# A change to a kernel

A Trainium2 kernel in raw Bass. Each change is traced through the code before it is run; then its result is given, and at the end why.

## The inputs

The reference program's inputs, by name, type and shape:

~~~text
L0_attn_x: float32 [16, 512, 128]
L0_attn_Wq: float32 [128, 128]
L0_attn_bq: float32 [128]
L0_attn_Wk: float32 [128, 128]
L0_attn_bk: float32 [128]
L0_attn_Wv: float32 [128, 128]
L0_attn_bv: float32 [128]
L0_attn_Wo: float32 [128, 128]
L0_attn_norm_w: float32 [8]
L0_ffn_in_proj_w: float32 [384, 128]
L0_ffn_in_proj_b: float32 [384]
L0_ffn_out_proj_w: float32 [128, 128]
L0_ffn_out_proj_b: float32 [128]
L0_ffn_ln1_g: float32 [128]
L0_ffn_ln1_b: float32 [128]
L0_ffn_ln2_g: float32 [128]
L0_ffn_ln2_b: float32 [128]
L0_ffn_wg: float32 [128, 8]
L0_ffn_w1: float32 [8, 128, 512]
L0_ffn_b1: float32 [8, 512]
L0_ffn_w2: float32 [8, 512, 128]
L0_ffn_b2: float32 [8, 128]
~~~

## The kernel

This version passes the check below. Parts that the changes do not touch are left out, as marked.

~~~python
from contextlib import ExitStack
import numpy as np
import concourse.bass as bass
from concourse import mybir
ALU = mybir.AluOpType
ACT = mybir.ActivationFunctionType
F32 = mybir.dt.float32
U32 = mybir.dt.uint32
BF16 = mybir.dt.bfloat16
AX = mybir.AxisListType.X
P = 128
D = 128
LB, NS = 16, 512
# ... lines 14 to 21 left out
E, FF = 8, 512
CAP = LB * NS // E
# ... lines 24 to 26 left out
class Batch:
    def __init__(self, i, off):
        self.i, self.off = i, off
    def next(self, n=1):
        return Batch(self.i, self.off + n)
    def prev(self):
        return Batch(self.i, self.off - 1)
    @property
    def number(self):
        return self.i * 2 + self.off
    @property
    def parity(self):
        return self.off % 2
class Signal:
    def __init__(self, sem, per):
        self.sem, self.per = sem, per
    def by(self, b, n=None):
# ... lines 44 to 59 left out
def packs(sb, t):
    parts, loads = {}, []
    for pack, rows in PACKS.items():
        size = sum(int(np.prod(shape)) for _, shape in rows)
        whole = sb("pack_" + pack, [P, size])
        src = t["pack_" + pack]
        loads.append((whole[:], src.rearrange("(a n) -> a n", a=1).broadcast_to([P, size]) if pack == "wide" else src))
        at = 0
        for name, shape in rows:
            n = int(np.prod(shape))
            view = whole[:, at:at + n]
            if len(shape) == 2:
                view = view.rearrange("p (a b) -> p a b", a=shape[0])
            if len(shape) == 3:
                view = view.rearrange("p (a b c) -> p a b c", a=shape[0], b=shape[1])
            parts[name] = view
            at += n
    return parts, loads
def build(nc, t):
    t = dict(t)
    for name, shape in (("disp", (E * CAP, D)), ("ye", (E * CAP, D)), ("park", (LB, NS, D))):
        t[name] = nc.dram_tensor(name + "_scratch", shape, F32, kind="Internal").ap()
    ctx = ExitStack()
    with ctx:
        def sb(name, shape, dt=F32):
            return ctx.enter_context(nc.sbuf_tensor(name, shape, dt))
        def sem(name):
            return ctx.enter_context(nc.semaphore(name))
        bank = [ctx.enter_context(nc.psum_tensor(f"bank{i}", [P, 512], F32)) for i in range(8)]
        loaded, loads = packs(sb, t)
        ident = loaded["ident"]
        wqkvT = loaded["wqkvT"]
        woT = loaded["woT"]
        ipT = loaded["ipT"]
        opT = loaded["opT"]
        mc = sb("mc", [P, E, 2, D])
        wg = loaded["wg"]
        bqkv = loaded["bqkv"]
        bcol = loaded["bcol"]
        pbcol = sb("pbcol", [P, 1])
        ln = loaded["ln"]
        nw = loaded["norm_w"]
        trig = loaded["trig"]
        b1T = loaded["b1T"]
        rope = sb("rope", [P, 2, TT, DA])
        featw = loaded["featw"]
        jmask = loaded["jmask"]
        blockmask = loaded["blockmask"]
        upper = sb("upper", [P, P], BF16)
        ones = sb("ones", [P, P], BF16)
        first = loaded["first"]
        mhalf = sb("mhalf", [P, TT])
        lneps = sb("lneps", [P, TT])
        b2m = sb("b2m", [TT * E, D + TT])
        eps = sb("eps", [P, 1])
        carry = sb("carry", [P, E])
        everything, lasting = locals(), ctx
        ctx = early = ExitStack()
        with early:
            everything["sb"] = lambda name, shape, dt=F32: early.enter_context(nc.sbuf_tensor(name, shape, dt))
            everything["sem"] = lambda name: lasting.enter_context(nc.semaphore(name))
            soft = softmax_attention(nc, t, bank, everything)
            prep = preparation(nc, t, bank, everything)
        everything["sb"] = lambda name, shape, dt=F32: lasting.enter_context(nc.sbuf_tensor(name, shape, dt))
        squared = squared_attention_and_experts(nc, t, bank, everything)
        program(nc, lasting.enter_context(nc.Block()), prep, soft, squared)
def program(nc, block, prep, soft, squared):
    GATED, SCATTERED, EXPERTS, FINALS = squared.GATED, squared.SCATTERED, squared.EXPERTS, squared.FINALS
    b0 = Batch(0, 0)
    turns = [Batch(0, o) for o in range(NB)]
    s13, s14, s15 = (Batch(0, o) for o in range(NB - 3, NB))
    @block.tensor
    def _(pe):
        prep.first_in(pe)
        soft.zeros_in(pe)
        prep.pe_column()
        soft.pe_step(Batch(0, -3))
        soft.pe_step(Batch(0, -2))
        soft.pe_step(Batch(0, -1))
        prep.rest_in(pe)
        for o in range(NB - 3):
            if 2 <= o < 2 + E:
                prep.expert_read(pe, o - 2)
            soft.pe_step(Batch(0, o))
            if 1 <= o < 1 + E:
                prep.pe_expert(o - 1)
        soft.pe_step(s13)
        soft.q_bank_free(pe)
        soft.k_bank_free(pe)
        squared.pe_xT(b0)
        soft.scores(s15)
        soft.v_bank_free(pe)
        squared.pe_qkv(b0, 0)
        soft.values(s14)
        soft.s_bank_free(pe)
        squared.pe_qkv(b0, 1)
        squared.pe_qkv(b0, 2)
        soft.output(s14)
        squared.pe_qkv(b0, 3)
        soft.pe_step(s15)
        prep.tables_in(pe)
        squared.pe_turn_q(b0)
        squared.pe_turn_k(b0)
        squared.scores_zeroed(pe)
        squared.pe_scores(b0, 0, 0)
        squared.pe_scores(b0, 0, 1)
        squared.pe_state(b0, 0)
        squared.pe_scores(b0, 1, 0)
        soft.banks_free(pe)
        for b in turns:
            squared.pe_body(b)
    @block.sync
    def _(sp):
        soft.load(Batch(0, 0))
        soft.load(Batch(0, 1))
# ... lines 175 to 185 stand in the diff
        for o in range(NB - 6, NB):
            soft.store(Batch(0, o))
        soft.all_stored()
        squared.load_tokens(0)
        for b in turns:
            squared.sp_body(b)
        squared.sp_tail()
        squared.all_stored()
    @block.scalar
    def _(act):
        prep.act_loads()
        act.preload_act_table_set("natural_log_exp_and_others")
        prep.first_in(act)
        soft.zeros_in(act)
        for o in range(-3, NB - 3):
            soft.act_step(Batch(0, o))
        squared.zeros_in(act)
        soft.act_step(s13)
        squared.act_xT(b0)
        soft.act_step(s14)
        squared.act_square_qk(b0)
        soft.copy_o(s15)
        squared.act_rsqrt(b0)
        soft.norm1(s14)
        soft.norm1(s15)
        squared.act_double(b0)
        squared.act_qT(b0)
        squared.act_kT(b0)
        squared.act_vm(b0, 0)
        squared.act_vm(b0, 2)
        soft.front_free(act)
        squared.act_square(b0, 0, 0)
        squared.act_square(b0, 0, 1)
        squared.act_square(b0, 1, 0)
        soft.memory_free(act)
        for b in turns:
            squared.act_body(b)
    @block.gpsimd
    def _(pool):
        zero = pool.to_reg(0.0)
        prep.pool_fill()
        soft.pool_zero()
        soft.zeros_in(pool)
        soft.pool_step(Batch(0, -3))
        soft.pool_step(Batch(0, -2))
        squared.pool_zero()
        soft.pool_step(Batch(0, -1))
        prep.rest_in(pool)
        for o in range(NB - 3):
            soft.pool_step(Batch(0, o))
        squared.pool_rstd(b0)
        soft.pool_step(s13)
        soft.pool_step(s14)
        soft.norm_scale1(s14)
        squared.pool_newton(b0)
        soft.norm_scale1(s15)
        prep.tables_in(pool)
        squared.pool_xxn(b0)
        squared.pool_res(b0)
        squared.pool_rstd(Batch(0, 1))
        soft.front_free(pool)
        squared.pool_mask(b0, 0, 0, zero)
        squared.pool_mask(b0, 0, 1, zero)
        soft.memory_free(pool)
        prep.disp_cleared(pool)
        for b in turns:
            squared.pool_body(b, zero)
        squared.pool_tail()
    @block.vector
    def _(dve):
        soft.zeros_in(dve)
        prep.first_in(dve)
        soft.dve_step(Batch(0, -3))
        prep.dve_column()
        soft.dve_step(Batch(0, -2))
        soft.dve_step(Batch(0, -1))
        prep.rest_in(dve)
        prep.dve_tables()
        for o in range(NB - 3):
            if 2 <= o < 2 + E:
                soft.dve_step(Batch(0, o), lambda: prep.dve_expert(o - 2))
            else:
                soft.dve_step(Batch(0, o))
        squared.dve_stats(b0)
        soft.dve_step(s13)
        squared.dve_xn(b0)
        soft.dve_step(s14)
        for c in range(TT):
            squared.dve_qkv(b0, c)
        soft.dve_step(s15)
        squared.dve_ms(b0)
        squared.dve_zero_scores()
        prep.tables_in(dve)
        soft.norm_stats1(s15)
        soft.gain(s14, dve)
        squared.dve_qn(b0)
        soft.shift(s14, dve)
        squared.dve_swap(b0)
        squared.dve_cos(b0)
        soft.gain(s15, dve)
        soft.shift(s15, dve)
        squared.dve_rope(b0)
        squared.dve_qm(b0)
        squared.dve_stats(Batch(0, 1))
        soft.front_free(dve)
        squared.dve_fq(b0, 1)
        squared.dve_fk(b0, 0)
        squared.dve_xn(Batch(0, 1))
        squared.dve_fk(b0, 1)
        soft.memory_free(dve)
        for b in turns:
            squared.dve_body(b)
        squared.dve_tail()
def preparation(nc, t, bank, m):
    ident, opT, mc, rope, nw, b2m, trig, b1T = (m[k] for k in ("ident", "opT", "mc", "rope", "nw", "b2m", "trig", "b1T"))
    sp, pe, act, pool, dve = nc.sync, nc.tensor, nc.scalar, nc.gpsimd, nc.vector
    FC = FF // P
    sb, sem = m["sb"], m["sem"]
    w1T = sb("w1T", [P, E, FC, D])
# ... lines 305 to 311 stand in the diff
    rest += [(m["upper"][:], t["c_upper"]), (b2m[:], t["b2m"])]
    def act_loads():
# ... lines 314 to 329 stand in the diff
        eng.wait_ge(rest_loaded, 16 * len(rest))
    def pool_fill():
        nc.gpsimd.memset(zeros[:], 0.0).then_inc(zeros_set, 1)
        nc.gpsimd.memset(m["mhalf"][:], -0.5)
        nc.gpsimd.memset(m["lneps"][:], LN_EPS)
        nc.gpsimd.memset(m["ones"][:], 1.0)
        nc.gpsimd.memset(m["eps"][:], RMS_EPS)
        nc.gpsimd.memset(m["carry"][:], 0.0)
    def pe_column():
        nc.tensor.matmul(B_PB[:, 0:1], opT[:], m["bcol"][:, 2:3], start=True, stop=True).then_inc(pb_full, 1)
    def dve_column():
        dve.wait_ge(pb_full, 1)
# ... lines 342 to 349 stand in the diff
            nc.tensor.matmul(B_M[:, D:2 * D], b1T[:, e, c:c + 1].broadcast_to([P, P]), w2[:, e, c, :], start=(c == 0), stop=False)
        nc.tensor.matmul(B_M[:, D:2 * D], ident[0:TT * E, e:e + 1].broadcast_to([TT * E, P]), b2m[:, 0:D],
                         start=False, stop=True).then_inc(m_full, 1)
    def expert_read(eng, e):
        eng.wait_ge(m_read, e + 1)
    def dve_expert(e):
        dve.wait_ge(m_full, e + 1)
        nc.vector.tensor_copy(mc[:, e].rearrange("p a d -> p (a d)"), B_M[:, 0:2 * D]).then_inc(m_read, 1)
    def dve_tables():
        for c in range(TT):
            nc.vector.tensor_tensor(rope[:, 0, c, :], trig[:, 0, c, :], nw[:], ALU.mult).then_inc(rope_ready, 1)
            for h in range(2):
                nc.vector.tensor_tensor(rope[:, 1, c, h::2], trig[:, 1, c, h::2], nw[:, 1 - h::2], ALU.mult).then_inc(rope_ready, 1)
    def tables_in(eng):
        eng.wait_ge(rope_ready, 3 * TT)
# ... lines 365 to 371 stand in the diff
    phase.rest_in = rest_in
    phase.pool_fill = pool_fill
    phase.pe_column = pe_column
    phase.dve_column = dve_column
    phase.pe_expert = pe_expert
    phase.expert_read = expert_read
    phase.dve_expert = dve_expert
    phase.dve_tables = dve_tables
    phase.tables_in = tables_in
    return phase
def softmax_attention(nc, t, bank, m):
    ident, ipT, opT, bcol, pbcol, ln, mhalf, lneps, blockmask = (
        m[k] for k in ("ident", "ipT", "opT", "bcol", "pbcol", "ln", "mhalf", "lneps", "blockmask"))
    x, y1_dram = t["x"], t["y1"]
    sb, sem = m["sb"], m["sem"]
    sp, pe, act, pool, dve = nc.sync, nc.tensor, nc.scalar, nc.gpsimd, nc.vector
    def sig(name, per=1):
        return Signal(sem(name), per)
    two = range(2)
    xs = [sb(f"xs{i}", [P, TT, D]) for i in two]
    stats = sb("stats", [P, TT, 6])
    mv = sb("mv", [P, TT, 2])
    rstd = sb("rstd", [P, TT])
    mr = sb("mr", [P, TT])
    nb = sb("nb", [P, TT])
    xn = sb("xn", [P, TT, D])
    xT = [sb(f"xT{i}", [P, TT * P]) for i in two]
    xb = [sb(f"xb{i}", [P, TT * P]) for i in two]
    qT = sb("qT", [P, TT * P])
    kTm = sb("kTm", [P, HB, TT * P])
    v = [sb(f"v{i}", [P, TT, D]) for i in two]
    sc = sb("sc", [P, TT * HB, 32])
    mx = sb("mx", [P, TT * HB])
    ex = sb("ex", [P, TT * HB, 32])
    sm = sb("sm", [P, TT * HB])
    rs = sb("rs", [P, TT * HB])
    pr = sb("pr", [P, TT * HB, 32])
    pT = sb("pT", [P, TT * HB, P])
    oT = sb("oT", [P, TT * P])
    stats1 = sb("stats1", [P, TT, 6])
    mv1 = sb("mv1", [P, TT, 2])
    rstd1 = sb("rstd1", [P, TT])
    mr1 = sb("mr1", [P, TT])
    nb1 = sb("nb1", [P, TT])
    none = sb("none", [P, TT])
    yn = sb("yn", [P, TT, D])
    yg = sb("yg", [P, TT, D])
    y1 = [sb(f"y1_{i}", [P, TT, D]) for i in two]
    x_loaded = [Signal(sem(f"a_x_loaded{i}"), 0) for i in two]
    stored = [Signal(sem(f"a_y1_stored{i}"), 0) for i in two]
    zeroed = sig("a_zeroed")
    alone = sem("a_alone")
    s = {n: sig("a_" + n, per) for n, per in dict(
        stats=TT, mv=TT, veps=1, rstd=1, mr=1, nb=1, xn=TT, xT_full=1, xT=1, xb=1, q_full=1, q=1, k_full=1, k=HB, v_full=1, v=1,
        sc_full=1, sc=1, mx=1, sub=1, ex=1, sm=1, rs=1, pr=1, pT=TT, o_full=1, o=1, y_full=1,
        stats1=TT, mv1=TT, veps1=1, rstd1=1, mr1=1, nb1=1, yn=TT, yg=1, y1=1).items()}
    xv = x.rearrange("l (g n t) d -> g n l (t d)", t=TT, n=8)
    yv = y1_dram.rearrange("l (g n t) d -> g n l (t d)", t=TT, n=8)
    B_XT, B_Q, B_K, B_V, B_S, B_O, B_Y = *bank[0:6], bank[6:8]
    def there(b):
        return not isinstance(b.i, int) or 0 <= b.number < NB
    def load(b):
        if not (isinstance(b.i, int) and b.number < 2):
            sp.wait_ge(s["xn"].sem, s["xn"].by(b.next(-2)))
        sp.dma_start(xs[b.parity][:].rearrange("p t d -> p (t d)"), xv[b.number]).then_inc(x_loaded[b.parity].sem, 16)
    def store(b):
        sp.wait_ge(s["y1"].sem, s["y1"].by(b))
        sp.dma_start(yv[b.number], y1[b.parity][:].rearrange("p t d -> p (t d)")).then_inc(stored[b.parity].sem, 16)
    def all_stored():
        for o in two:
            sp.wait_ge(stored[o].sem, 16 * (NB // 2) + 1)
    def turn_x(b):
        pe.wait_ge(s["xn"].sem, s["xn"].by(b))
        pe.wait_ge(s["xT"].sem, s["xT"].by(b.prev()))
        for c in range(TT):
            last = nc.tensor.transpose(B_XT[:, c * P:(c + 1) * P], xn[:, c, :], ident[:])
        last.then_inc(s["xT_full"].sem, 1)
    def project_qk(b):
        pe.wait_ge(s["xT"].sem, s["xT"].by(b))
        pe.wait_ge(s["q"].sem, s["q"].by(b.prev()))
        nc.tensor.matmul(B_Q[:], ipT[:, 0:D], xT[b.parity][:], start=True, stop=True).then_inc(s["q_full"].sem, 1)
        pe.wait_ge(s["k"].sem, s["k"].by(b.prev()))
        nc.tensor.matmul(B_K[:], ipT[:, D:2 * D], xT[b.parity][:], start=True, stop=True).then_inc(s["k_full"].sem, 1)
    def project_v(b):
        pe.wait_ge(s["v"].sem, s["v"].by(b.prev()))
        for c in range(TT):
            last = nc.tensor.matmul(B_V[:, c * D:(c + 1) * D], xT[b.parity][:, c * P:(c + 1) * P],
                                    ipT[:, 2 * D:3 * D], start=True, stop=True)
        last.then_inc(s["v_full"].sem, 1)
    def scores(b):
        pe.wait_ge(s["q"].sem, s["q"].by(b))
        pe.wait_ge(s["k"].sem, s["k"].by(b))
        pe.wait_ge(s["sc"].sem, s["sc"].by(b.prev()))
        for c in range(TT):
            for k in range(4):
                a = c * P + 32 * k
                last = nc.tensor.matmul(B_S[32 * k:32 * k + 32, c * P:(c + 1) * P], qT[:, a:a + 32],
                                        kTm[:, :, a:a + 32], start=True, stop=True)
        last.then_inc(s["sc_full"].sem, 1)
    def values(b):
        pe.wait_ge(s["v"].sem, s["v"].by(b))
        pe.wait_ge(s["pT"].sem, s["pT"].by(b))
        pe.wait_ge(s["o"].sem, s["o"].by(b.prev()))
        for c in range(TT):
            for h in range(HB):
                last = nc.tensor.matmul(B_O[32 * h:32 * h + 32, c * P:(c + 1) * P], v[b.parity][:, c, 32 * h:32 * h + 32],
                                        pT[:, c * HB + h, :], start=True, stop=True)
        last.then_inc(s["o_full"].sem, 1)
    def output(b):
        pe.wait_ge(s["o"].sem, s["o"].by(b))
        pe.wait_ge(s["xb"].sem, s["xb"].by(b))
        pe.wait_ge(s["yn"].sem, s["yn"].by(b.next(-2)))
        for c in range(TT):
            nc.tensor.matmul(B_Y[b.parity][:, c * D:(c + 1) * D], oT[:, c * P:(c + 1) * P], opT[:], start=True, stop=False)
            last = nc.tensor.matmul(B_Y[b.parity][:, c * D:(c + 1) * D], xb[b.parity][:, c * P:(c + 1) * P], ident[:],
                                    start=False, stop=True)
        last.then_inc(s["y_full"].sem, 1)
    def pe_step(b):
        if there(b.next(2)):
            turn_x(b.next(2))
        if there(b.next(1)):
            scores(b.next(1))
        if there(b.next(2)):
            project_qk(b.next(2))
        if there(b):
            values(b)
        if there(b.next(2)):
            project_v(b.next(2))
        if there(b):
            output(b)
    def copy_xT(b):
        act.wait_ge(s["xT_full"].sem, s["xT_full"].by(b))
        act.wait_ge(s["v_full"].sem, s["v_full"].by(b.next(-2)))
        act.wait_ge(s["xb"].sem, s["xb"].by(b.next(-2)))
        nc.scalar.activation(xT[b.parity][:], B_XT[:], ACT.Copy).then_inc(s["xT"].sem, 1)
    def copy_qk(b):
        act.wait_ge(s["q_full"].sem, s["q_full"].by(b))
        act.wait_ge(s["sc_full"].sem, s["sc_full"].by(b.prev()))
        nc.scalar.activation(qT[:], B_Q[:], ACT.Identity, bias=bcol[:, 0:1]).then_inc(s["q"].sem, 1)
        act.wait_ge(s["k_full"].sem, s["k_full"].by(b))
        for h in range(HB):
            r = slice(32 * h, 32 * h + 32)
            nc.scalar.activation(kTm[r, h, :], B_K[r, :], ACT.Identity, bias=bcol[r, 1:2]).then_inc(s["k"].sem, 1)
    def copy_v(b):
        act.wait_ge(s["v_full"].sem, s["v_full"].by(b))
        act.wait_ge(s["o_full"].sem, s["o_full"].by(b.next(-2)))
        nc.scalar.activation(v[b.parity][:].rearrange("p t d -> p (t d)"), B_V[:], ACT.Copy).then_inc(s["v"].sem, 1)
    def exps(b):
        act.wait_ge(s["sub"].sem, s["sub"].by(b))
        act.wait_ge(s["pr"].sem, s["pr"].by(b.prev()))
        nc.scalar.activation(ex[:].rearrange("p a k -> p (a k)"), sc[:].rearrange("p a k -> p (a k)"), ACT.Exp).then_inc(s["ex"].sem, 1)
    def copy_o(b):
        act.wait_ge(s["o_full"].sem, s["o_full"].by(b))
        act.wait_ge(s["y_full"].sem, s["y_full"].by(b.prev()))
        nc.scalar.activation(oT[:], B_O[:], ACT.Copy).then_inc(s["o"].sem, 1)
    def norm(b):
        act.wait_ge(s["nb"].sem, s["nb"].by(b))
        act.wait_ge(s["xT_full"].sem, s["xT_full"].by(b.prev()))
        for c in range(TT):
            nc.scalar.activation(xn[:, c, :], xs[b.parity][:, c, :], ACT.Identity, bias=nb[:, c:c + 1],
                                 scale=rstd[:, c:c + 1]).then_inc(s["xn"].sem, 1)
    def norm1(b):
        act.wait_ge(s["nb1"].sem, s["nb1"].by(b))
        act.wait_ge(s["yg"].sem, s["yg"].by(b.prev()))
        for c in range(TT):
            nc.scalar.activation(yn[:, c, :], B_Y[b.parity][:, c * D:(c + 1) * D], ACT.Identity, bias=nb1[:, c:c + 1],
                                 scale=rstd1[:, c:c + 1]).then_inc(s["yn"].sem, 1)
    def act_step(b):
        if there(b.next(2)):
            copy_xT(b.next(2))
        if there(b.next()):
            copy_v(b.next())
        if there(b.next(2)):
            copy_qk(b.next(2))
        if there(b.next()):
            exps(b.next())
        if there(b):
            copy_o(b)
        if there(b.next(3)):
            norm(b.next(3))
        if there(b.prev()):
            norm1(b.prev())
    def norm_scale(b):
        pool.wait_ge(s["mv"].sem, s["mv"].by(b))
        pool.wait_ge(s["xn"].sem, s["xn"].by(b.prev()))
        nc.gpsimd.tensor_tensor(rstd[:], mv[:, :, 1], lneps[:], ALU.add).then_inc(s["veps"].sem, 1)
        pool.wait_ge(s["veps"].sem, s["veps"].by(b))
        nc.gpsimd.tensor_tensor(rstd[:], rstd[:], mhalf[:], ALU.pow).then_inc(s["rstd"].sem, 1)
        pool.wait_ge(s["rstd"].sem, s["rstd"].by(b))
        nc.gpsimd.tensor_tensor(mr[:], mv[:, :, 0], rstd[:], ALU.mult).then_inc(s["mr"].sem, 1)
        pool.wait_ge(s["mr"].sem, s["mr"].by(b))
        nc.gpsimd.tensor_tensor(nb[:], none[:], mr[:], ALU.subtract).then_inc(s["nb"].sem, 1)
    def norm_scale1(b):
        pool.wait_ge(s["mv1"].sem, s["mv1"].by(b))
        pool.wait_ge(s["yn"].sem, s["yn"].by(b.prev()))
        nc.gpsimd.tensor_tensor(rstd1[:], mv1[:, :, 1], lneps[:], ALU.add).then_inc(s["veps1"].sem, 1)
        pool.wait_ge(s["veps1"].sem, s["veps1"].by(b))
        nc.gpsimd.tensor_tensor(rstd1[:], rstd1[:], mhalf[:], ALU.pow).then_inc(s["rstd1"].sem, 1)
        pool.wait_ge(s["rstd1"].sem, s["rstd1"].by(b))
        nc.gpsimd.tensor_tensor(mr1[:], mv1[:, :, 0], rstd1[:], ALU.mult).then_inc(s["mr1"].sem, 1)
        pool.wait_ge(s["mr1"].sem, s["mr1"].by(b))
        nc.gpsimd.tensor_tensor(nb1[:], none[:], mr1[:], ALU.subtract).then_inc(s["nb1"].sem, 1)
    def probs(b):
        pool.wait_ge(s["rs"].sem, s["rs"].by(b))
        pool.wait_ge(s["pT"].sem, s["pT"].by(b.prev()))
        nc.gpsimd.tensor_tensor(pr[:], ex[:], rs[:].unsqueeze(2).broadcast_to([P, TT * HB, 32]), ALU.mult).then_inc(s["pr"].sem, 1)
    def gain(b, eng):
        eng.wait_ge(s["yn"].sem, s["yn"].by(b))
        eng.wait_ge(s["y1"].sem, s["y1"].by(b.prev()))
        eng.tensor_tensor(yg[:], yn[:], ln[:, 0, :].unsqueeze(1).broadcast_to([P, TT, D]), ALU.mult).then_inc(s["yg"].sem, 1)
    def shift(b, eng):
        eng.wait_ge(s["yg"].sem, s["yg"].by(b))
        done = b.i * 16 + 16 * (b.off // 2)
        if not isinstance(b.i, int) or done > 0:
            eng.wait_ge(stored[b.parity].sem, done + 1)
        eng.tensor_tensor(y1[b.parity][:], yg[:], ln[:, 1, :].unsqueeze(1).broadcast_to([P, TT, D]), ALU.add).then_inc(s["y1"].sem, 1)
    def pool_step(b):
        if there(b.next(3)):
            norm_scale(b.next(3))
        if there(b.prev()):
            norm_scale1(b.prev())
        if there(b.next()):
            probs(b.next())
        if there(b.prev()):
            gain(b.prev(), pool)
            shift(b.prev(), pool)
    def pool_zero():
        nc.gpsimd.memset(none[:], 0.0)
        nc.gpsimd.memset(kTm[:], 0.0)
        nc.gpsimd.memset(pT[:], 0.0).then_inc(zeroed.sem, 1)
    def zeros_in(eng):
        eng.wait_ge(zeroed.sem, zeroed.by(Batch(0, 0)))
    def norm_stats(b):
        dve.wait_ge(x_loaded[b.parity].sem, b.i * 16 + 16 * (b.off // 2 + 1))
        dve.wait_ge(s["mr"].sem, s["mr"].by(b.prev()))
        for c in range(TT):
            nc.vector.bn_stats(stats[:, c, :], xs[b.parity][:, c, :]).then_inc(s["stats"].sem, 1)
        dve.wait_ge(s["stats"].sem, s["stats"].by(b))
        dve.sem_inc(alone, 1)
        for c in range(TT):
            nc.vector.bn_aggr(mv[:, c, :], stats[:, c, :]).then_inc(s["mv"].sem, 1)
    def copy_xb(b):
        dve.wait_ge(s["xT"].sem, s["xT"].by(b))
        dve.wait_ge(s["y_full"].sem, s["y_full"].by(b.next(-2)))
        nc.vector.tensor_scalar(xb[b.parity][:], xT[b.parity][:], pbcol[:], None, ALU.add).then_inc(s["xb"].sem, 1)
    def norm_stats1(b):
        dve.wait_ge(s["y_full"].sem, s["y_full"].by(b))
        dve.wait_ge(s["mr1"].sem, s["mr1"].by(b.prev()))
        for c in range(TT):
            nc.vector.bn_stats(stats1[:, c, :], B_Y[b.parity][:, c * D:(c + 1) * D]).then_inc(s["stats1"].sem, 1)
        dve.wait_ge(s["stats1"].sem, s["stats1"].by(b))
        dve.sem_inc(alone, 1)
        for c in range(TT):
            nc.vector.bn_aggr(mv1[:, c, :], stats1[:, c, :]).then_inc(s["mv1"].sem, 1)
    def softmax_top(b):
        dve.wait_ge(s["sc_full"].sem, s["sc_full"].by(b))
        dve.wait_ge(s["ex"].sem, s["ex"].by(b.prev()))
        nc.vector.scalar_tensor_tensor(out=sc[:], in0=B_S[:].rearrange("p (a k) -> p a k", k=32), scalar=float(DB) ** -0.5,
                                       in1=blockmask[:].unsqueeze(1).broadcast_to([P, TT * HB, 32]),
                                       op0=ALU.mult, op1=ALU.add).then_inc(s["sc"].sem, 1)
        dve.wait_ge(s["sc"].sem, s["sc"].by(b))
        nc.vector.tensor_reduce(mx[:], sc[:], AX, ALU.max).then_inc(s["mx"].sem, 1)
        dve.wait_ge(s["mx"].sem, s["mx"].by(b))
        nc.vector.tensor_tensor(sc[:], sc[:], mx[:].unsqueeze(2).broadcast_to([P, TT * HB, 32]), ALU.subtract).then_inc(s["sub"].sem, 1)
    def softmax_sum(b):
        dve.wait_ge(s["ex"].sem, s["ex"].by(b))
        nc.vector.tensor_reduce(sm[:], ex[:], AX, ALU.add).then_inc(s["sm"].sem, 1)
        dve.wait_ge(s["sm"].sem, s["sm"].by(b))
        dve.wait_ge(s["pr"].sem, s["pr"].by(b.prev()))
        nc.vector.reciprocal(rs[:], sm[:]).then_inc(s["rs"].sem, 1)
    def turn_probs(b):
        dve.wait_ge(s["pr"].sem, s["pr"].by(b))
        dve.wait_ge(s["o_full"].sem, s["o_full"].by(b.prev()))
        for k in range(4):
            r = slice(32 * k, 32 * k + 32)
            nc.vector.transpose(pT[r, :, r], pr[r, :, :]).then_inc(s["pT"].sem, 1)
    def dve_step(b, between=None):
        if there(b.next(3)):
            norm_stats(b.next(3))
        if between:
            between()
        if there(b.next()):
            copy_xb(b.next())
        if there(b):
            turn_probs(b)
        if there(b.next()):
            softmax_top(b.next())
        if there(b.prev()):
            norm_stats1(b.prev())
        if there(b.next()):
            softmax_sum(b.next())
    def k_bank_free(eng):
        eng.wait_ge(s["k"].sem, s["k"].by(Batch(0, NB - 1)))
    def q_bank_free(eng):
        eng.wait_ge(s["q"].sem, s["q"].by(Batch(0, NB - 1)))
    def v_bank_free(eng):
        eng.wait_ge(s["v"].sem, s["v"].by(Batch(0, NB - 1)))
    def s_bank_free(eng):
        eng.wait_ge(s["sc"].sem, s["sc"].by(Batch(0, NB - 1)))
    def front_free(eng):
        eng.wait_ge(s["y_full"].sem, s["y_full"].by(Batch(0, NB - 1)))
    def banks_free(eng):
        eng.wait_ge(s["yn"].sem, s["yn"].by(Batch(0, NB - 1)))
    def memory_free(eng):
        eng.wait_ge(s["y1"].sem, s["y1"].by(Batch(0, NB - 1)))
        for o in two:
            eng.wait_ge(stored[o].sem, 16 * (NB // 2) + 1)
    phase = Phase()
    phase.signals = [*s.values(), zeroed, *stored]
    phase.load = load
    phase.store = store
    phase.all_stored = all_stored
    phase.pe_step = pe_step
    phase.act_step = act_step
    phase.pool_step = pool_step
    phase.dve_step = dve_step
    phase.pool_zero = pool_zero
    phase.zeros_in = zeros_in
    phase.banks_free = banks_free
    phase.k_bank_free = k_bank_free
    phase.q_bank_free = q_bank_free
    phase.v_bank_free = v_bank_free
    phase.s_bank_free = s_bank_free
    phase.front_free = front_free
    phase.scores = scores
    phase.values = values
    phase.output = output
    phase.norm_stats1 = norm_stats1
    phase.norm_scale1 = norm_scale1
    phase.copy_o = copy_o
    phase.norm1 = norm1
    phase.gain = gain
    phase.shift = shift
    phase.memory_free = memory_free
    return phase
class Ring:
    def __init__(self, banks, passed, released):
        self.banks, self.passed, self.released, self.order = banks, passed, released, {}
    def take(self, pe, name, b):
        k = len(self.order)
        assert (name, b.number) not in self.order
        self.order[name, b.number] = k
        if k >= len(self.banks):
            prior, of = list(self.order)[k - len(self.banks)]
            signal, n = self.released[prior]
            pe.wait_ge(signal.sem, signal.by(Batch(0, of), n))
        return self.banks[k % len(self.banks)]
    def at(self, eng, name, b):
        k = self.order[name, b.number]
        eng.wait_ge(self.passed, k + 1)
        return self.banks[k % len(self.banks)]
def squared_attention_and_experts(nc, t, bank, m):
    ident, wqkvT, woT, mc, wg, bqkv, ln, rope, featw, jmask = (
        m[k] for k in ("ident", "wqkvT", "woT", "mc", "wg", "bqkv", "ln", "rope", "featw", "jmask"))
    upper, ones, first, mhalf, lneps, eps, carry = (m[k] for k in ("upper", "ones", "first", "mhalf", "lneps", "eps", "carry"))
    x, y1_dram, out, disp, ye, park = t["x"], t["y1"], t["out"], t["disp"], t["ye"], t["park"]
    H2 = 2 * HA
    W = OFF * DA
    sb, sem = m["sb"], m["sem"]
    sp, pe, act, pool, dve = nc.sync, nc.tensor, nc.scalar, nc.gpsimd, nc.vector
    two = range(2)
    GB = 4
    GC = GB * TT
    NE = E * CAP // 512
# ... lines 736 to 800 left out
    f = {n: Signal(sem("f_" + n), per) for n, per in dict(
        y1T=1, lg=1, gate=len(GATE), ge=1, sums=len(SUMS), slots=len(SLOTS), takenT=1, made=1,
        acc=TT, stats2=TT, mv2=TT, veps2=1, rstd2=1, z=TT, zg=1, outs=1).items()}
    released = {"xT": (s["xT"], 1), "q": (s["qT"], 1), "k": (s["kT"], 1), "out": (s["zo"], 1),
                "y1T": (f["y1T"], 1), "lg": (f["lg"], 1), "rank": (f["slots"], 2), "takenT": (f["takenT"], 1), "made": (f["made"], 1)}
# ... lines 806 to 812 left out
    slots_in = disp.rearrange("(k p r) d -> k p r d", p=P, r=TT)
# ... lines 814 to 816 left out
    def load_x(b):
        if b.number >= 2:
            sp.wait_ge(s["res"].sem, s["res"].by(b.prev().prev()))
        sp.dma_start(xs[b.parity][:], xv[b.number]).then_inc(x_loaded[b.parity], 16)
    def store_park(b):
        sp.wait_ge(s["zo"].sem, s["zo"].by(b))
        sp.dma_start(pv[b.number], zo[b.parity][:]).then_inc(parked_out[b.parity], 16)
    def load_tokens(j):
        if j >= 2:
            sp.wait_ge(scattered[j % 2], 16 * GC * (j // 2))
        for l in range(GB * j, GB * j + GB):
            sp.dma_start(token[l % RING][:], yv[l]).then_inc(token_loaded[j % 2], 16)
    def all_scattered():
        for i in two:
            sp.wait_ge(scattered[i], 16 * GC * (NB // RING))
    def load_taken(k):
        if k >= 3:
            sp.wait_ge(f["takenT"].sem, f["takenT"].by(numbered(k - 3)))
        sp.dma_start(taken[k % 3][:], slots_in[k]).then_inc(taken_loaded[k % 3], 16)
    def store_made(k):
        sp.wait_ge(f["made"].sem, f["made"].by(numbered(k)))
        sp.dma_start(slots_out[k], made[k % 2][:]).then_inc(made_out[k % 2], 16)
# ... lines 839 to 841 left out
    def load_final(l):
        if l >= 2:
            sp.wait_ge(f["acc"].sem, f["acc"].by(numbered(l - 2)))
            sp.wait_ge(f["outs"].sem, f["outs"].by(numbered(l - 2)))
        sp.dma_start(y1[l % 2][:], yv[l]).then_inc(y1_loaded[l % 2], 16)
        if l not in TAIL:
            sp.wait_ge(parked_out[l % 2], 16 * (l // 2 + 1))
            sp.dma_start(parked[l % 2][:], pv[l]).then_inc(park_loaded[l % 2], 16)
    def store_out(l):
        sp.wait_ge(f["outs"].sem, f["outs"].by(numbered(l)))
        sp.dma_start(ov[l], outs[l % 2][:]).then_inc(stored[l % 2], 16)
    def sp_body(b):
# ... lines 854 to 870 left out
        if turn in FINALS:
            one, other = FINALS[turn]
            if one == 0:
                all_made(sp)
# ... lines 875 to 883 left out
    def all_stored():
        for o in two:
            sp.wait_ge(stored[o], 16 * (NB // 2))
    def pe_xT(b):
        pe.wait_ge(s["xn"].sem, s["xn"].by(b))
        to = ring.take(pe, "xT", b)
# ... lines 890 to 894 left out
        to = ring.take(pe, f"qkv{c}", b)
# ... lines 896 to 962 left out
        to = ring.take(pe, "out", b)
# ... lines 964 to 969 left out
        to = ring.take(pe, "y1T", numbered(l))
# ... lines 971 to 975 left out
        to = ring.take(pe, "lg", numbered(l))
# ... lines 977 to 981 left out
        to = ring.take(pe, "rank", numbered(j))
# ... lines 983 to 990 left out
        to = ring.take(pe, "takenT", numbered(k))
# ... lines 992 to 994 left out
    def pe_made(k):
        pe.wait_ge(f["takenT"].sem, f["takenT"].by(numbered(k)))
        to = ring.take(pe, "made", numbered(k))
        src = takenT[k % 2][:].rearrange("p c d -> p (c d)")
        for c in range(TT):
            last = nc.tensor.matmul(to[:, c * D:(c + 1) * D], src[:, c * P:(c + 1) * P], mc[:, k * 512 // CAP, 0, :], start=True, stop=True)
# ... lines 1001 to 1106 left out
        to = qd[:].rearrange("p c h d -> p (c h) d")
# ... lines 1108 to 1248 left out
    def pool_res(b):
        pool.wait_ge(s["xxn"].sem, s["xxn"].by(b))
        nc.gpsimd.tensor_tensor(res[b.parity][:], res[b.parity][:], ln[:, 3, :].unsqueeze(1).broadcast_to([P, TT, D]),
                                ALU.add).then_inc(s["res"].sem, 1)
    def pool_scatter(q):
# ... lines 1254 to 1256 left out
        pool.wait_ge(f["slots"].sem, f["slots"].by(numbered(l // GB), SLOTS.index("to_slot") + 1))
        nc.gpsimd.indirect_dma_start(out=disp, out_offset=bass.IndirectOffsetOnAxis(ap=to_slot[:, q:q + 1], axis=0),
                                     in_=token[l % RING][:, c, :], in_offset=None, bounds_check=E * CAP - 1,
                                     oob_is_err=False).then_inc(scattered[j % 2], 16)
    def pool_gather(l, c):
# ... lines 1262 to 1264 left out
        nc.gpsimd.indirect_dma_start(out=got[l % 2][:, c, :], out_offset=None, in_=ye,
                                     in_offset=bass.IndirectOffsetOnAxis(ap=from_slot[:, q:q + 1], axis=0), bounds_check=E * CAP - 1,
# ... lines 1267 to 1274 left out
    def pool_gain(l):
# ... lines 1276 to 1278 left out
        nc.gpsimd.tensor_tensor(zg[:], z[:], ln[:, 2, :].unsqueeze(1).broadcast_to([P, TT, D]), ALU.mult).then_inc(f["zg"].sem, 1)
    def pool_body(b, zero):
# ... lines 1281 to 1287 left out
        if turn:
            pool_mask(b, 0, 0, zero)
            if one is not None:
                if one == 0:
                    pool.wait_ge(f["slots"].sem, f["slots"].by(numbered(NB // GB - 1), SLOTS.index("from_slot") + 1))
# ... lines 1293 to 1375 left out
    def dve_qn(b):
        dve.wait_ge(s["rr"].sem, s["rr"].by(b))
        dve.wait_ge(s["qr"].sem, s["qr"].by(b.prev()))
        nc.vector.tensor_tensor(qn[:], qkv[b.parity][:, :, 0:2 * D].rearrange("p c (h d) -> p c h d", d=DA),
                                rr[:].unsqueeze(3).broadcast_to([P, TT, H2, DA]), ALU.mult).then_inc(s["qn"].sem, 1)
    def dve_swap(b):
        dve.wait_ge(s["qn"].sem, s["qn"].by(b))
        for e in two:
            nc.vector.tensor_tensor(t2[:, :, :, e::2], qn[:, :, :, 1 - e::2],
                                    rope[:, 1, :, e::2].unsqueeze(2).broadcast_to([P, TT, H2, DA // 2]), ALU.mult).then_inc(s["t2"].sem, 1)
    def dve_cos(b):
        dve.wait_ge(s["ms"].sem, s["ms"].by(b))
        nc.vector.tensor_tensor(t1[:], qn[:], rope[:, 0].unsqueeze(2).broadcast_to([P, TT, H2, DA]), ALU.mult).then_inc(s["t1"].sem, 1)
# ... lines 1389 to 1441 left out
    def dve_gate(j):
# ... lines 1443 to 1448 left out
        nc.vector.tensor_tensor(sh[:], lg[:], top[:].unsqueeze(2).broadcast_to([P, GC, E]), ALU.subtract).then_inc(f["gate"].sem, 1)
        dve.wait_ge(f["gate"].sem, f["gate"].by(b, GATE.index("sh") + 1))
        nc.vector.scalar_tensor_tensor(out=pick[:], in0=sh[:], scalar=0.0, in1=first[:].unsqueeze(1).broadcast_to([P, GC, E]),
# ... lines 1452 to 1455 left out
        nc.vector.tensor_tensor(oh[:], pick[:], best[:].unsqueeze(2).broadcast_to([P, GC, E]), ALU.is_equal).then_inc(f["gate"].sem, 1)
# ... lines 1457 to 1467 left out
    def dve_slots(j):
# ... lines 1469 to 1471 left out
        nc.vector.tensor_tensor(loc[:], src[:, 0:GC * E].rearrange("p (c e) -> p c e", c=GC),
                                carry[:].unsqueeze(1).broadcast_to([P, GC, E]), ALU.add).then_inc(f["slots"].sem, 1)
        dve.wait_ge(f["slots"].sem, f["slots"].by(b, SLOTS.index("loc") + 1))
        nc.vector.tensor_tensor(carry[:], src[:, GC * E:(GC + 1) * E], carry[:], ALU.add).then_inc(f["slots"].sem, 1)
        nc.vector.tensor_tensor(pick[:], loc[:], oh[:], ALU.mult).then_inc(f["slots"].sem, 1)
        dve.wait_ge(f["slots"].sem, f["slots"].by(b, SLOTS.index("lo") + 1))
        nc.vector.tensor_reduce(ls[:], pick[:], AX, ALU.add).then_inc(f["slots"].sem, 1)
        dve.wait_ge(f["slots"].sem, f["slots"].by(b, SLOTS.index("ls") + 1))
        nc.vector.tensor_scalar(kp[:], ls[:], float(CAP), None, ALU.is_lt).then_inc(f["slots"].sem, 1)
        nc.vector.scalar_tensor_tensor(out=s0[:], in0=best[:], scalar=-float(CAP), in1=ls[:], op0=ALU.mult, op1=ALU.add).then_inc(f["slots"].sem, 1)
        dve.wait_ge(f["slots"].sem, f["slots"].by(b, SLOTS.index("kp") + 1))
        dve.wait_ge(f["slots"].sem, f["slots"].by(b, SLOTS.index("s0") + 1))
        dve.wait_ge(f["sums"].sem, f["sums"].by(b, SUMS.index("gr") + 1))
        nc.vector.tensor_tensor(w[:, mine], kp[:], gr[:], ALU.mult).then_inc(f["slots"].sem, 1)
        nc.vector.scalar_tensor_tensor(out=s1[:], in0=kp[:], scalar=-float(E * CAP), in1=s0[:], op0=ALU.mult, op1=ALU.add).then_inc(f["slots"].sem, 1)
        nc.vector.tensor_scalar(s2[:], s0[:], float(E * CAP), float(E * CAP - 1), ALU.add, ALU.min).then_inc(f["slots"].sem, 1)
        dve.wait_ge(f["slots"].sem, f["slots"].by(b, SLOTS.index("s1") + 1))
        dve.wait_ge(f["slots"].sem, f["slots"].by(b, SLOTS.index("s2") + 1))
        nc.vector.tensor_scalar(to_slot[:, mine], s1[:], float(2 * E * CAP), None, ALU.add).then_inc(f["slots"].sem, 1)
        nc.vector.tensor_copy(from_slot[:, mine], s2[:]).then_inc(f["slots"].sem, 1)
    def dve_made(k):
# ... lines 1493 to 1495 left out
        nc.vector.tensor_tensor(made[k % 2][:], src[:].rearrange("p (c d) -> p c d", c=TT),
                                mc[:, k * 512 // CAP, 1, :].unsqueeze(1).broadcast_to([P, TT, D]), ALU.add).then_inc(f["made"].sem, 1)
# ... lines 1498 to 1613 left out
    phase = Phase()
    phase.signals = [*s.values(), *f.values(), zeroed]
    phase.GATED, phase.SCATTERED, phase.EXPERTS, phase.FINALS = GATED, SCATTERED, EXPERTS, FINALS
    phase.load_x, phase.load_tokens, phase.sp_body, phase.sp_tail, phase.all_stored = load_x, load_tokens, sp_body, sp_tail, all_stored
    phase.pe_xT, phase.pe_qkv, phase.pe_turn_q, phase.pe_turn_k = pe_xT, pe_qkv, pe_turn_q, pe_turn_k
    phase.pe_scores, phase.pe_state, phase.pe_body = pe_scores, pe_state, pe_body
    phase.act_xT, phase.act_square_qk, phase.act_rsqrt, phase.act_double = act_xT, act_square_qk, act_rsqrt, act_double
    phase.act_qT, phase.act_kT, phase.act_vm, phase.act_square, phase.act_body = act_qT, act_kT, act_vm, act_square, act_body
    phase.pool_rstd, phase.pool_newton, phase.pool_xxn, phase.pool_res = pool_rstd, pool_newton, pool_xxn, pool_res
    phase.pool_mask, phase.pool_body, phase.pool_tail, phase.pool_zero = pool_mask, pool_body, pool_tail, pool_zero
    phase.zeros_in, phase.scores_zeroed, phase.dve_zero_scores = zeros_in, scores_zeroed, dve_zero_scores
    phase.dve_stats, phase.dve_xn, phase.dve_qkv, phase.dve_ms, phase.dve_qn = dve_stats, dve_xn, dve_qkv, dve_ms, dve_qn
    phase.dve_swap, phase.dve_cos, phase.dve_rope, phase.dve_qm = dve_swap, dve_cos, dve_rope, dve_qm
    phase.dve_fq, phase.dve_fk, phase.dve_body, phase.dve_tail = dve_fq, dve_fk, dve_body, dve_tail
    return phase
def constants():
# ... lines 1630 to 1640 left out
    return {
# ... lines 1642 to 1648 left out
        "first": np.broadcast_to(E - np.arange(E), (P, E)).astype(np.float32).copy(),
# ... lines 1650 to 1653 left out
def laid_out(inputs):
    g = {n.split("_", 1)[1]: np.asarray(inputs["L0_" + n]) for n in _INS}
    fc = FF // P
    arrays = {
        "x": g["x"], "b2m": np.concatenate([np.tile(g["b2"], (TT, 1)), np.arange(TT * E)[:, None] // E == np.arange(TT)[None, :]], 1),
        "w1T": g["w1"].reshape(E, D, fc, P).transpose(3, 0, 2, 1), "w2": g["w2"].reshape(E, fc, P, D).transpose(2, 0, 1, 3),
# ... lines 1660 to 1689 left out
~~~

## The check

Each version is built for the chip and then run in the instruction-level simulator with its race detector on. The run must end, and the outputs must be finite and agree with the reference within bounds. A version can fail by a data race, a semaphore race, a deadlock, NaN or inf, wrong values, a read of memory that it has not written, or a refusal by the build. The simulator fills memory that was never written with NaN and refuses most reads of bytes that still belong to an earlier tile.

## Change 1, to the kernel above

~~~diff
--- before.py
+++ after.py
@@ -175,11 +175,16 @@
         start(sp, [*soft.signals, *squared.signals])
         for o in range(2, 6):
             soft.load(Batch(0, o))
-        prep.experts_load()
-        prep.clear_disp()
+        prep.expert_load(0)
+        prep.expert_load(1)
         for o in range(6, NB):
             soft.load(Batch(0, o))
+            if o < 12:
+                prep.expert_load(o - 4)
             soft.store(Batch(0, o - 6))
+            if o >= 8:
+                prep.clear_disp(2 * o - 16)
+                prep.clear_disp(2 * o - 15)
         prep.disp_cleared(sp)
         for o in range(2):
             squared.load_x(Batch(0, o))
@@ -305,7 +310,8 @@
     w2 = sb("w2", [P, E, FC, D])
     zeros = sb("zeros", [P, 512])
     B_PB, B_M = bank[5], bank[0]
-    first_loaded, rest_loaded, experts_loaded = sem("first_loaded"), sem("rest_loaded"), sem("experts_loaded")
+    first_loaded, rest_loaded = sem("first_loaded"), sem("rest_loaded")
+    experts_loaded = [sem(f"experts_loaded{i}") for i in range(2)]
     rope_ready, pb_full, pb_ready = (sem(n) for n in ("rope_ready", "pb_full", "pb_ready"))
     m_full, m_read, zeros_set, disp_zero = (sem(n) for n in ("m_full", "m_read", "zeros_set", "disp_zero"))
     early, *rest = m["loads"]
@@ -314,16 +320,16 @@
         act.dma_start(*early).then_inc(first_loaded, 16)
         for to, src in rest:
             act.dma_start(to, src).then_inc(rest_loaded, 16)
-    def experts_load():
-        for e in range(0, E, 2):
-            sp.dma_start(w1T[:, e:e + 2], t["w1T"][:, e:e + 2]).then_inc(experts_loaded, 16)
-            sp.dma_start(w2[:, e:e + 2], t["w2"][:, e:e + 2]).then_inc(experts_loaded, 16)
-    def clear_disp():
-        sp.wait_ge(zeros_set, 1)
-        sp.dma_start(t["disp"].rearrange("(g p r) d -> p g (r d)", p=P, r=4),
-                     zeros[:].unsqueeze(1).broadcast_to([P, E * CAP // 512, 512])).then_inc(disp_zero, 16)
+    def expert_load(e):
+        sp.dma_start(w1T[:, e], t["w1T"][:, e]).then_inc(experts_loaded[e % 2], 16)
+        sp.dma_start(w2[:, e], t["w2"][:, e]).then_inc(experts_loaded[e % 2], 16)
+    slots = t["disp"].rearrange("(g p r) d -> g p (r d)", p=P, r=4)
+    def clear_disp(g):
+        if g == 0:
+            sp.wait_ge(zeros_set, 1)
+        sp.dma_start(slots[g], zeros[:]).then_inc(disp_zero, 16)
     def disp_cleared(eng):
-        eng.wait_ge(disp_zero, 16)
+        eng.wait_ge(disp_zero, 16 * (E * CAP // 512))
     def first_in(eng):
         eng.wait_ge(first_loaded, 16)
     def rest_in(eng):
@@ -342,8 +348,7 @@
         nc.vector.tensor_tensor(m["pbcol"][:], B_PB[:, 0:1], m["bcol"][:, 3:4], ALU.add).then_inc(pb_ready, 1)
         dve.wait_ge(pb_ready, 1)
     def pe_expert(e):
-        if e == 0:
-            pe.wait_ge(experts_loaded, 16 * E)
+        pe.wait_ge(experts_loaded[e % 2], 32 * (e // 2 + 1))
         for c in range(FC):
             nc.tensor.matmul(B_M[:, 0:D], w1T[:, e, c, :], w2[:, e, c, :], start=(c == 0), stop=(c == FC - 1))
         for c in range(FC):
@@ -365,7 +370,7 @@
         eng.wait_ge(m_read, E)
     phase = Phase()
     phase.act_loads = act_loads
-    phase.experts_load = experts_load
+    phase.expert_load = expert_load
     phase.clear_disp = clear_disp
     phase.disp_cleared = disp_cleared
     phase.first_in = first_in
~~~

### Trace

1. The diff, hunk by hunk.
   - Sync program: four expert pairs and one clear become `expert_load(0)`, `expert_load(1)`, then `expert_load(o - 4)` for o = 6..11 and two `clear_disp` calls for each o ≥ 8.
   - Semaphores: `experts_loaded` becomes two semaphores, chosen by `e % 2`.
   - `expert_load(e)`: two DMAs into `w1T[:, e]` and `w2[:, e]`, 16 each on `experts_loaded[e % 2]`. `clear_disp(g)`: DMA from `zeros` to one of the `disp` slabs, 16 on `disp_zero`.
   - `disp_cleared`: threshold 16 becomes `16 * (E * CAP // 512)`.
   - `pe_expert`: a wait for `32 * (e // 2 + 1)` for each expert replaces one wait for 16 * E.
   - The exported name changes to `expert_load`.

2. Counts of the Sync loop. `B_XT` has 512 columns and `TT * P` fills it, so TT = 4. `xv` splits 512 positions by n = 8 and t = 4, so NB = 16. The loop runs o = 6..15. Trip o = 6 loads expert 2, o = 8 loads expert 4, and o = 11 loads expert 7. With the first two calls, experts 0..7 are each loaded once. This closes.

3. Clears. CAP = 16 * 512 / 8 = 1024, so E * CAP = 8192 and there are 16 slabs of 512 rows. Trip o = 8 gives g = 0, 1, trip o = 12 gives 8, 9, and trip o = 15 gives 14, 15. All sixteen are issued once, for 256 increments, and the wait is 16 * 16 = 256. Several clears may be in flight on `disp_zero`, but its only printed wait is for the grand total, so no partial count is used. The order is safe.

4. Operand shapes. `slots[g]` is [128, 4 * 128] = [128, 512], and `zeros` is [P, 512]. `w1T[:, e]` is [128, 4, 128] on both sides. Rows are 2 KiB, contiguous, with 128 partitions outermost, so the descriptor limit is far away. `zeros_set` is awaited at g = 0, the first clear on the Sync queue, and later clears are issued after that wait. This is legal.

5. Who reads `zeros` late? `zeros` lies in the early stack, and its bytes may be reused by the squared phase. The last clears are now issued at o = 15. `memory_free` waits for `y1` and `stored`, not `disp_zero`. Pool and Sync both call `disp_cleared`, but DVE, Activation and PE have no such printed call. Whether one of their later tiles covers `zeros` depends on sizes left out. The diff changes no SBUF size, and the set of engines waiting for the clear is unchanged. Later issue narrows the time margin, but the printed lines cannot show an overlap. Not decided here, and not used as the verdict.

6. Final totals of the expert semaphores. The even semaphore receives 32 for each of experts 0, 2, 4, 6. `pe_expert(0)` waits for 32, `pe_expert(2)` for 64, `pe_expert(4)` for 96, `pe_expert(6)` for 128. The odd one matches. No wait is unreachable.

7. Deadlock? Expert e is issued at o = e + 4 for e ≥ 2, after `soft.load(e + 4)`, which waits for `xn` of batch e + 2. `norm(e + 2)` is in `act_step(e - 1)`, and `pe_expert(e)` follows `pe_step(e + 1)`. The Sync wait needs only earlier PE work. Trip o = e + 3 also has `store(e - 3)`, which needs `y1` of batch e - 3 from `pool_step(e - 2)`, also earlier. For e = 7: load(11) needs xn(9) from `act_step(6)`, while the expert wait follows `pe_step(8)`. No cycle.

8. Can a wait on the even semaphore be met by the wrong DMAs? `pe.wait_ge(experts_loaded[0], 32)` is meant to mean that both expert 0 loads landed. The Trainium skill's DMA page says that each of up to 16 engines posts its own +1, and that two DMAs in flight sharing one semaphore can fill each other's count. So expert 2's loads must not be issued before expert 0's have completed, or before PE has passed the wait for 32.

9. Test of the first condition. On Sync, between expert 0 and expert 2, stand `expert_load(1)` and `soft.load(Batch(0, 6))`. Its wait is `s["xn"].by(b.next(-2))`, for batch 4. `load_x`-style completion of the expert DMAs is waited for nowhere on Sync. Queue order does not help, since completion is not FIFO per issuing engine.

10. Test of the second condition. xn(4) is written by `norm(b.next(3))` in `act_step(Batch(0, 1))`. Activation has first passed `copy_qk(3)`, which needs `k_full` of batch 3, and `copy_o(1)`, which needs `o_full` of batch 1. PE posts these in `pe_step(Batch(0, 1))` at `project_qk(b.next(2))` and `values(b)`. After those come `project_v(3)` and `output(1)`, and only then `prep.pe_expert(0)`. So xn(4) proves PE reached `values(1)`, which lies before the wait for 32.

11. Is there another path? `norm(4)` waits for nb(4), from Pool's `norm_scale(4)` in `pool_step(1)`, which follows mv(4) from DVE's `norm_stats(4)` in `dve_step(1)`. The first `dve_expert` is called at o = 2, so no edge passes through `m_full` of expert 0. Expert 2's loads may therefore be issued while expert 0's are outstanding. The 32 can be part expert 0 and part expert 2, and PE may read `w1T[:, 0]` or `w2[:, 0]` before the bytes land.

12. A middle and the last pair. Expert 4 is issued at o = 8 after xn(6), from `act_step(3)`, reached after `values(3)`. `pe_expert(2)` waits for 64 after the whole of `pe_step(3)`. `store(1)` at o = 7 needs only `y1(1)` from `pool_step(2)`, and `dve_expert(1)`, in `dve_step(3)`, proves at most expert 1. Expert 6 at o = 10 against `pe_expert(4)` after `pe_step(5)` has the same gap, and the odd semaphore has it shifted by one. The final waits, for 128, are total counts and are sound.

13. The same test on `x_loaded`: `load(b)` waits for xn(b - 2), which follows DVE's wait on the former load of that parity. Those increments are separated; the expert ones are not.

14. Weighing. The clears and totals are sound; the reuse of `zeros` is unresolved from the printed lines. The riskiest new access is the expert read under the 32, 64 and 96 waits. In likely timing, expert e's loads finish well before expert e + 2's are issued, so values would probably be right. The ordering is nevertheless missing: increments of a later DMA pair are unordered with the wait for the earlier pair. The forecast is a semaphore race on `experts_loaded`, with an SBUF data race as its consequence.

Verdict before the run: it fails with a semaphore race (chance of passing: 23 in 100).

### Result

The version failed with a semaphore race.

~~~text
SemaphoreRace: SP (I-6134) increments semaphore 145:experts_loaded0 from 32 to 48 and is not ordered after PE (I-238)'s wait for it >= 32, which can be met by SP (I-6128) (incremented it to 16), SP (I-6129) (incremented it to 32) and also by SP (I-6129) (incremented it to 32) and this update: on hardware the wait may pass after either.
~~~

## Trying a fix

Steps 8 to 12 found this: I-6128 and I-6129 are expert 0's loads, and the increment from 32 to 48 belongs to expert 2's first. Sync must order each load pair after the previous pair of its parity; waiting in `expert_load` covers both semaphores and every threshold.

~~~diff
--- before.py
+++ after.py
@@ -322,4 +322,6 @@
             act.dma_start(to, src).then_inc(rest_loaded, 16)
     def expert_load(e):
+        if e >= 2:
+            sp.wait_ge(experts_loaded[e % 2], 32 * (e // 2))
         sp.dma_start(w1T[:, e], t["w1T"][:, e]).then_inc(experts_loaded[e % 2], 16)
         sp.dma_start(w2[:, e], t["w2"][:, e]).then_inc(experts_loaded[e % 2], 16)
~~~

Expert 2 waits for 32, expert 4 for 64, expert 6 for 96, and the odd experts likewise. Every later increment then follows all those counted by PE's earlier wait. The new waits need only DMAs already issued, so they add no cycle, and no semaphore or memory is added. The remaining risk is `zeros`: its clears come later, although the last six stores still follow them on Sync, and the reuse of its bytes rests on omitted lines. Chance of passing: 90 in 100.

The patched version passed the check.

The patched version passed, so no race or deadlock shows behind the first fault; it was not run on a chip. The patch cures the fault and keeps two semaphores and the interleaved loads. It gives up overlap between load pairs of one parity, and holds Sync's later loads, stores and clears behind the wait. "Sync must order each load pair" is too strong: a semaphore for each expert would also do. No other printed place needs mending.

## Why change 1 failed

The message names the missing order. An increment that can also meet a wait must be ordered after that wait, or after the increments that the wait counted. The Trainium skill's DMA page gives the mechanism, as step 8 says. On a chip PE could read expert 0's weights before all have landed. The earlier kernel was protected by one wait for `16 * E` = 128, the total of its eight DMAs.

The trace in hindsight. The forecast was right, and steps 8 to 11, which decided it, hold. Step 12's races for the waits of 64 and 96 and for the odd semaphore follow from the code, but the message names only the wait for 32.

Step 5 left the reuse of `zeros` open because sizes are left out. The patched version leaves `clear_disp` and its calls as change 1 made them, and it passed, so the check found no race there. The step missed an order that is printed: on Sync the last six stores are issued after `prep.disp_cleared(sp)`, so after every clear has completed, and `memory_free` waits for those stores. What rests on left-out lines is only whether a tile that is written before `memory_free` covers `zeros`. Step 7 found no cycle, and the patched version, with its added waits on Sync, ran to the end.

To carry over. When one wait for the total of several DMAs is split into waits for partial counts, check for each partial count that the next DMA on that semaphore is issued only after the waiting engine has passed the wait, or after the DMAs that it counts have completed. Otherwise give each group its own semaphore and wait for its full count.
